# A change to a kernel

A Trainium2 kernel in raw Bass. Each change is traced through the code before it is run; then its result is given, and at the end why.

## The inputs

From the reference program:

~~~python
kernel_name = 'mk_gnn_resnorm_d1_gnn_r64_a9a081'
_drawn_inputs = setup_inputs
def setup_inputs(seed: int=0):
    np.random.seed(seed)
    _w = jnp.asarray
    def _rec_inputs():
        import jax
        import jax.numpy as jnp
        _gk = jax.random.key(seed)
        x = -0.000202 + 1 * jax.random.normal(jax.random.fold_in(_gk, 1), (100000, 64), jnp.float32)
        src = jax.random.randint(jax.random.fold_in(_gk, 2), (50000,), 0, 100000, jnp.int32)
        dst = jax.random.randint(jax.random.fold_in(_gk, 3), (50000,), 0, 100000, jnp.int32)
        _o = jnp.argsort(dst, stable=True)
        src = src[_o]
        dst = dst[_o]
        edge_attr_32 = -8.62073e-06 + 0.999901 * jax.random.normal(jax.random.fold_in(_gk, 12), (50000, 32), jnp.float32)
        return (x, src, dst, edge_attr_32)
    x, src, dst, edge_attr_32 = _rec_inputs()
    def _L0_gnn_setup():
        import jax, jax.numpy as jnp
        import numpy as np
        IN_DIM, E_DIM, OUT_DIM = (64, 32, 64)
        N_NODES, N_EDGES = (100000, 15625)
        NEG_SLOPE = 0.2
        key = jax.random.key(seed)
        ks = jax.random.split(key, 9)
        gain = float(np.sqrt(2.0))
        def xavier(k, shape):
            fan_out, fan_in = shape
            std = gain * np.sqrt(2.0 / (fan_in + fan_out))
            return jax.random.normal(k, shape, dtype=jnp.float32) * std
        nfeats = jax.random.normal(ks[0], (N_NODES, IN_DIM), dtype=jnp.float32)
        efeats = jax.random.normal(ks[1], (N_EDGES, E_DIM), dtype=jnp.float32)
        src = jax.random.randint(ks[2], (N_EDGES,), 0, N_NODES, dtype=jnp.int32)
        dst = jax.random.randint(ks[3], (N_EDGES,), 0, N_NODES, dtype=jnp.int32)
        proj_w = xavier(ks[4], (OUT_DIM, IN_DIM + E_DIM))
        attn_w = xavier(ks[5], (1, 2 * IN_DIM))
        attn_b = jnp.zeros((1,), dtype=jnp.float32)
        apply_w = xavier(ks[6], (OUT_DIM, IN_DIM + OUT_DIM))
        apply_b = jnp.zeros((OUT_DIM,), dtype=jnp.float32)
        return {'nfeats': nfeats, 'efeats': efeats, 'src': src, 'dst': dst, 'proj_w': proj_w, 'attn_w': attn_w, 'attn_b': attn_b, 'apply_w': apply_w, 'apply_b': apply_b}
    _L0_gnn_all = _L0_gnn_setup()
    _L0_gnn_in = {k: v for k, v in _L0_gnn_all.items() if k in ('proj_w', 'attn_w', 'attn_b', 'apply_w', 'apply_b')}
    del _L0_gnn_all
    return {'x': x, 'src': src, 'dst': dst, 'edge_attr_32': edge_attr_32, 'L0_gnn_proj_w': _L0_gnn_in['proj_w'], 'L0_gnn_attn_w': _L0_gnn_in['attn_w'], 'L0_gnn_attn_b': _L0_gnn_in['attn_b'], 'L0_gnn_apply_w': _L0_gnn_in['apply_w'], 'L0_gnn_apply_b': _L0_gnn_in['apply_b']}
def setup_inputs(seed=0):
    import zlib
    import numpy as np
    out = dict(_drawn_inputs(seed))
    spreads = {'L0_gnn_apply_b': (0.0, 0.1)}
    factors = {}
    for name, (base, spread) in spreads.items():
        noise = np.random.default_rng([zlib.crc32(name.encode()), seed]).standard_normal(out[name].shape)
        drawn = base * np.exp(spread * noise) if base else spread * noise
        out[name] = jnp.asarray(drawn.astype(out[name].dtype))
    for name, factor in factors.items():
        out[name] = (out[name] * factor).astype(out[name].dtype)
    return out
~~~

## The kernel

This version passes the check below. Parts that the changes do not touch are left out, as marked.

~~~python
import concourse.bass as bass
from concourse import mybir
from contextlib import ExitStack
FP32, BF16, I32 = mybir.dt.float32, mybir.dt.bfloat16, mybir.dt.int32
ALU, ACT, AX = mybir.AluOpType, mybir.ActivationFunctionType, mybir.AxisListType
P = 128
N_NODES, N_EDGES, F, FE = 100000, 50000, 64, 32
FV = F + FE
NPB = 224
PW = NPB // 2
NW = -(-N_NODES // NPB)
NQ = -(-NW // 4)
LAST_NODES = N_NODES - (NW - 1) * NPB
RING = 12
VRING = 6
NEAR = 6
NSB = -(-NQ // 4)
WC = -(-NSB * 16 // 80) * 16
NWP = 5 * WC
RE = 400
RQ = N_EDGES // RE
OT = 2
NO_NODE = 2 * N_NODES
BIG = 1.0e30
EPS = 1.0e-5
LEAK = 0.2
def gnn_kernel(nc, x, src, dst, ef, proj_w, attn_w, attn_b, apply_w, apply_b, out):
    pair_scratch = nc.dram_tensor("pair_scratch", (NWP, P), BF16, kind="Internal").ap()
    local_scratch = nc.dram_tensor("local_scratch", (NWP, P), BF16, kind="Internal").ap()
    ctx = ExitStack()
    with ctx:
        def sb(name, shape, dt=FP32):
            return ctx.enter_context(nc.sbuf_tensor(name, shape, dt))
        def sem(name):
            return ctx.enter_context(nc.semaphore(name))
        bank = [ctx.enter_context(nc.psum_tensor(f"bank{i}", [P, 512], FP32)) for i in range(8)]
# ... lines 37 to 45 left out
        part_i = sb("part_i", [P, 1], I32)
        part_f = sb("part_f", [P, 1])
        slot_i = sb("slot_i", [P, OT], I32)
        slot = sb("slot", [P, OT])
        pair_col_i = iota_i
        ones_col = sb("ones_col", [P, 1])
# ... lines 52 to 82 left out
        o_valid = sb("o_valid", [P, OT])
        start_row = sb("start_row", [1, NWP], I32)
        chunk_no = sb("chunk_no", [P, 1])
        block_no = sb("block_no", [P, 1])
        block_node = sb("block_node", [P, 1])
        last_node = sb("last_node", [P, 1])
        block_key = sb("block_key", [P, 1])
        chunk_begin = sb("chunk_begin", [P, 1])
        chunk_edge = sb("chunk_edge", [P, 1])
        chunk_node = sb("chunk_node", [P, 1])
        total_i = sb("total_i", [P, 1], I32)
        chunk_i = sb("chunk_i", [P, 2], I32)
        src_now = sb("src_now", [P, 2, 24], I32)
        v_sb = sb("v_sb", [P, VRING, 4, FV])
        x_sb = sb("x_sb", [PW, RING, 4, 2 * F])
        vt_sb = sb("vt_sb", [FV, 2, 4, P])
        xt_sb = sb("xt_sb", [P, RING, 4, PW])
        pair_b = sb("pair_b", [PW, 4, 4 * P], BF16)
        hot_t = sb("hot_t", [PW, 2, 4 * P], BF16)
        sd_rest = sb("sd_rest", [PW, 2, 8])
        sd_parts = sb("sd_parts", [PW, 2, 8, 3], BF16)
        ds_parts = sb("ds_parts", [P, 16, 6])
        dst_score = sb("dst_score", [P, 16])
        logit = sb("logit", [P, 16])
        logit_l = sb("logit_l", [P, 16])
        run_max = sb("run_max", [16, P])
        seg_max = sb("seg_max", [16, P])
        shifted = sb("shifted", [16, P])
        weight = sb("weight", [16, P])
        run_sum = sb("run_sum", [16, P])
        last_sum = sb("last_sum", [16, P])
        seg_sum = sb("seg_sum", [16, P])
        col_rcp = sb("col_rcp", [P, 16])
        alpha = sb("alpha", [P, 3, 16])
        hot = sb("hot", [P, 2, 4, PW])
        y2 = sb("y2", [P, RING, 4, 2, F + 1])
        r_sb = sb("r_sb", [PW, 4, 8, F])
        stats = sb("stats", [PW, 4, 8, 6])
        mean2 = sb("mean2", [PW, 4, 8])
# ... lines 122 to 130 left out
        def sb_early(name, shape, dt=FP32):
            return early.enter_context(nc.sbuf_tensor(name, shape, dt))
# ... lines 133 to 221 left out
        c_weight = sb("c_weight", [PW, 2, P])
        c_sum = sb("c_sum", [PW, 2])
        z_sum = sb("z_sum", [PW, 2])
        z_acc = sb("z_acc", [PW, 2, F])
        c_weight_t = sb("c_weight_t", [P, 2, PW])
        divisor = sb("divisor", [PW, 2])
        inverse = sb("inverse", [PW, 2])
        c_h = sb("c_h", [PW, 2, F])
        c_r = sb("c_r", [PW, 2, F])
        c_stats = sb("c_stats", [PW, 2, 6])
        c_moments = sb("c_moments", [PW, 2, 2])
        c_ln = sb("c_ln", [PW, 2])
        c_rstd = sb("c_rstd", [PW, 2])
        c_out = sb("c_out", [PW, 2, F])
        vt_ps = bank[0][0:FV, :].rearrange("p (w e) -> p w e", w=4)
        xt_ps = bank[1][:, 0:4 * PW].rearrange("p (w n) -> p w n", w=4)
        y_ps = bank[2][:, 0:4 * (F + 1)].rearrange("p (w f) -> p w f", w=4)
        h_ps = [bank[3], bank[4]]
        sd_ps = bank[5][0:PW, :].rearrange("p (r c) -> p r c", r=2)[:, :, 0:8]
        ds_ps = bank[6][:, 0:288].rearrange("p (r w c) -> p r w c", r=3, w=16)
        o_vt_ps = bank[0][0:FV, 0:OT * P]
        o_xt_ps = bank[0][0:F, OT * P:2 * OT * P]
        o_prod_ps = bank[1].rearrange("p (t c) -> p t c", t=OT)
        o_z_ps = bank[2][:, 0:OT * P].rearrange("p (t c) -> p t c", t=OT)
        o_key_ps = bank[5][:, 0:OT * P]
        o_logit_ps = bank[5][:, OT * P:2 * OT * P]
        across_ps = bank[7][:, 0:NWP]
        first_diag = y2[0:WC, RING - 1, :, :, :].rearrange("p w j f -> p (w j f)")[:, 0:NWP]
        across_ones = y2[0:WC, RING - 3, :, :, :].rearrange("p w j f -> p (w j f)")[:, 0:P]
        margin_diag = y2[0:WC, RING - 2, :, :, :].rearrange("p w j f -> p (w j f)")[:, 0:NWP]
        row_ps = bank[7][0:16, 0:P]
        weight_ps = bank[7][:, P:P + 16]
        sum_ps = bank[7][:, P + 16:P + 32]
        s_iota = sem("s_iota")
        s_weights = [sem(f"s_weights{i}") for i in range(11)]
        s_ds = sem("s_ds")
        s_pad = sem("s_pad")
# ... lines 259 to 288 left out
        s_hot_t = sem("s_hot_t")
        s_parts = sem("s_parts")
        s_score = sem("s_score")
        s_dst_part = sem("s_dst_part")
        s_logit = sem("s_logit")
        s_links = sem("s_links")
# ... lines 295 to 357 left out
        FIX_STEPS = 28
        def ge(eng, s, n):
            if not (isinstance(n, int) and n <= 0):
                eng.wait_ge(s, n)
        def part(eng):
            eng.sem_inc(s_parted, 1)
        def quads(eng, step, last_step):
            for q in range(last_step + 1):
                step(q, q % RING, q // RING)
        def all_stored(eng):
            for slot in range(3):
                n = len(range(slot, NQ, 3))
                extra = NW - 4 * (NQ - 1) - 1 if (NQ - 1) % 3 == slot else 0
                eng.wait_ge(s_store[slot], 16 * (n + extra + 1))
        def repair(eng, fix):
            eng.wait_ge(s_total, 1)
            total = eng.value_load(total_i[0:1, 0:1], min_val=0, max_val=2 * NW + N_EDGES // P)
            with eng.If(total > 0):
                with eng.Fori(0, total) as g:
                    fix(g)
        def is_quad(q):
            return not isinstance(q, int) or 0 <= q < NQ
        def is_pair_step(q, j):
            return j % 2 == 0 and is_quad(q - 12)
        def is_batch_step(q, j, lag):
            return (j - lag) % 4 == 3 and (not isinstance(q, int) or 3 <= q - lag < 4 * NSB)
        def slot_round(j, i, lag, ring):
            k = j - lag
            return k % ring, i * (RING // ring) + k // ring + 1
        block = ctx.enter_context(nc.Block())
        @block.sync
        def _(sp):
            def nodes(q, j):
                if isinstance(q, int) and q == NQ - 1:
                    for w in range(NW - 4 * (NQ - 1)):
                        g = 4 * q + w
                        n_here = min(NPB, N_NODES - g * NPB)
                        sp.dma_start(x_sb[0:n_here // 2, j, w, :],
                                     x[g * NPB:g * NPB + n_here, :].rearrange("(p j) f -> p (j f)", j=2)
                                     ).then_inc(s_x[j], 16)
                else:
                    sp.dma_start(x_sb[:, j, :, :],
                                 x[bass.ds(q * (4 * NPB), 4 * NPB), :].rearrange("(w p j) f -> p w (j f)", w=4, j=2)
                                 ).then_inc(s_x[j], 16)
# ... lines 402 to 406 left out
            sp.dma_start(prev_i[1:RQ, :], dst[0:(RQ - 1) * RE].rearrange("(q e) -> q e", e=RE)[:, RE - 1:RE],
                         allow_slow_non_contiguous=True).then_inc(s_weights[1], 16)
            sp.dma_start(proj_sb[:], proj_w).then_inc(s_weights[3], 16)
            sp.dma_start(a2_sb[:], apply_w[:, F:2 * F]).then_inc(s_weights[4], 16)
            sp.dma_start(a1_twice[:, 0:F], apply_w[:, 0:F]).then_inc(s_weights[5], 16)
            sp.dma_start(a1_twice[:, F:2 * F], apply_w[:, 0:F]).then_inc(s_weights[6], 16)
            sp.dma_start(edge_w[0:F, F:F + 1], attn_w[:, 0:F].rearrange("o f -> f o"),
                         allow_slow_non_contiguous=True).then_inc(s_weights[7], 16)
            sp.dma_start(attn_dst[0:F, 0:1], attn_w[:, F:2 * F].rearrange("o f -> f o"),
                         allow_slow_non_contiguous=True).then_inc(s_weights[8], 16)
            sp.dma_start(attn_dst[F:P, 1:2], attn_w[:, F:2 * F].rearrange("o f -> f o"),
                         allow_slow_non_contiguous=True).then_inc(s_weights[8], 16)
            sp.dma_start(attn_b_col[:], attn_b.unsqueeze(0).to_broadcast([P, 1])).then_inc(s_weights[9], 16)
            sp.dma_start(bias_f[:], apply_b.unsqueeze(0).to_broadcast([3, F])).then_inc(s_weights[10], 16)
            for q in range(NEAR):
                nodes(q, q)
            def features(q, j):
                if not is_quad(q):
                    return
                ge(sp, s_tr, q - VRING + 1)
                _, edges = nc.values_load_multi_w_load_instructions(
                    start_row[0:1, bass.ds(q * 4, 4)], engines=[mybir.EngineType.SP], min_val=0, max_val=N_EDGES - P,
                    skip_runtime_bounds_check_because="the row is clamped to N_EDGES - P where it is made")
                for w in range(4):
                    sp.dma_start(v_sb[:, j % VRING, w, F:FV], ef[bass.ds(edges[w], P), :]
                                 ).then_inc(s_ef[j % VRING], 16)
# ... lines 433 to 443 left out
            def load(q, j):
                if not is_quad(q):
                    return
                ge(sp, s_r, q - RING + 1)
                ge(sp, s_tr, q - RING + 1)
                if not isinstance(q, int) or q >= RING - 1:
                    nodes(q, j)
                ge(sp, s_hot_t, q - 3)
                sp.dma_start(pair_b[:, j % 4, :],
                             pair_scratch[bass.ds(q * 4, 4), :].rearrange("w e -> (w e)").unsqueeze(0)
                             .to_broadcast([PW, 4 * P])).then_inc(s_loc[j % 4], 16)
            def step(q, j, i):
# ... lines 456 to 458 left out
                if is_quad(m):
# ... lines 460 to 464 left out
                    if isinstance(m, int) and m == NQ - 1:
                        for w in range(NW - 4 * (NQ - 1)):
                            g = 4 * m + w
                            n_here = min(NPB, N_NODES - g * NPB)
                            sp.dma_start(out[g * NPB:g * NPB + n_here, :].rearrange("(p j) f -> p (j f)", j=2),
                                         out_sb[0:n_here // 2, slot, 2 * w:2 * w + 2, :]
                                         .rearrange("p c f -> p (c f)")).then_inc(s_store[slot], 16)
                    else:
                        sp.dma_start(out[bass.ds(m * (4 * NPB), 4 * NPB), :]
                                     .rearrange("(w p j) f -> p w (j f)", w=4, j=2),
                                     out_sb[:, slot, :, :].rearrange("p (w j) f -> p w (j f)", w=4)
                                     ).then_inc(s_store[slot], 16)
            load(0, 0)
            for q in range(NEAR, RING - 1):
# ... lines 479 to 482 left out
        def _(pool):
# ... lines 484 to 500 left out
            def step(q, j, i):
                if not is_quad(q):
                    return
                if j % 6 == 0:
                    pool.wait_ge(s_src, i * 2 + j // 6 + 1)
                ge(pool, s_tr, q - VRING + 1)
                part(pool)
                for w in range(4):
                    pool.indirect_dma_start(out=v_sb[:, j % VRING, w, 0:F], out_offset=None, in_=x,
                                            in_offset=bass.IndirectOffsetOnAxis(
                                                ap=src_now[:, j // 6, 4 * (j % 6) + w:4 * (j % 6) + w + 1], axis=0)
                                            ).then_inc(s_gath[j % VRING], 16)
# ... lines 513 to 542 left out
            def fix(g):
                pool.wait_ge(s_where, g + 1)
                part(pool)
                edge = pool.value_load(chunk_i[0:1, 0:1], min_val=0, max_val=N_EDGES - P)
                node = pool.value_load(chunk_i[0:1, 1:2], min_val=0, max_val=N_NODES - NPB)
                pool.dma_start(c_src[:], src[bass.ds(edge, P)].unsqueeze(1),
                               allow_slow_non_contiguous=True).then_inc(s_c_src, 16)
                pool.dma_start(c_x[:], x[bass.ds(node, NPB), :].rearrange("(p j) f -> p (j f)", j=2)
                               ).then_inc(s_c_x, 16)
                pool.dma_start(c_v[:, F:FV], ef[bass.ds(edge, P), :]).then_inc(s_c_ef, 16)
                pool.wait_ge(s_c_src, g * 16 + 16)
                part(pool)
                pool.indirect_dma_start(out=c_v[:, 0:F], out_offset=None, in_=x,
                                        in_offset=bass.IndirectOffsetOnAxis(ap=c_src[:, 0:1], axis=0)
                                        ).then_inc(s_c_gath, 16)
                pool.dma_start(c_dst_i[:], dst[bass.ds(edge, P)].unsqueeze(0).to_broadcast([PW, P])
                               ).then_inc(s_c_dst, 16)
                pool.wait_ge(s_c_out, g + 1)
                part(pool)
                all_stored(pool)
                pool.dma_start(out[bass.ds(node, NPB), :].rearrange("(p j) f -> p (j f)", j=2),
                               c_out[:].rearrange("p j f -> p (j f)")).then_inc(s_c_store, 16)
                pool.wait_ge(s_c_store, g * 16 + 16)
                part(pool)
            repair(pool, fix)
        @block.scalar
        def _(act):
            nc.scalar.preload_act_table_set("natural_log_exp_and_others")
            def step(q, j, i):
                m = q - 13
                if is_quad(q):
                    act.wait_ge(s_tr, q + 1)
                    ge(act, s_ys, q - 1)
                    nc.scalar.copy(vt_sb[:, j % 2, :, :], vt_ps)
                    ge(act, s_h, q - RING + 1)
                    nc.scalar.copy(xt_sb[:, j, :, :], xt_ps).then_inc(s_cp, 1)
                    if j % 6 == 5 and not (isinstance(q, int) and q + 7 >= NQ):
                        act.wait_ge(s_setup, 1)
                        nc.scalar.copy(src_now[:, j // 6, :], src_col[:, bass.ds((q + 7) * 4, 24)]).then_inc(s_src, 1)
                def scales():
                    t, at = i * 6 + (j - 12) // 2, (j - 12) % 4
                    act.wait_ge(s_var, t * 3 + 3)
                    nc.scalar.activation(ln_var[:, at:at + 2, :], var64[:, at:at + 2, :], ACT.Ln,
                                         bias=eps_col[0:PW, :], scale=1.0 / F).then_inc(s_ln, 1)
                    act.wait_ge(s_ln, t * 2 + 1)
                    nc.scalar.activation(rstd[:, at:at + 2, :], ln_var[:, at:at + 2, :], ACT.Exp,
                                         scale=-0.5).then_inc(s_ln, 1)
                def normalise():
                    act.wait_ge(s_shift, i * 6 + (j - 13) // 2 + 1)
                    slot, n = slot_round(j, i, 13, 3)
                    act.wait_ge(s_store[slot], 16 * n)
                    for b in range(8):
                        last = nc.scalar.activation(out_sb[:, slot, b, :], r_sb[:, (j - 13) % 4, b, :], ACT.Identity,
                                                    bias=shift[:, (j - 13) % 4, b:b + 1],
                                                    scale=rstd[:, (j - 13) % 4, b:b + 1])
                    last.then_inc(s_norm, 1)
                if isinstance(q, int) and q == NQ + 10:
                    normalise()
                    scales()
                else:
                    if is_pair_step(q, j):
                        scales()
                    if is_quad(m) and not (isinstance(q, int) and m == NQ - 1):
                        normalise()
                if is_batch_step(q, j, 3):
                    k = i * 3 + (j - 6) // 4
                    act.wait_ge(s_soft, k * 6 + 3)
                    ge(act, s_col, k)
                    nc.scalar.activation(weight[:], shifted[:], ACT.Exp).then_inc(s_exp, 1)
                if isinstance(q, int) and q == NQ + 1:
                    act.wait_ge(s_o_tr, 1)
                    nc.scalar.copy(o_vt[:].rearrange("p t e -> p (t e)"), o_vt_ps)
                    nc.scalar.copy(o_xt[:].rearrange("p t e -> p (t e)"), o_xt_ps).then_inc(s_o_cp, 1)
                if isinstance(q, int) and q == NQ + 5:
                    act.wait_ge(s_o_max, 1)
                    nc.scalar.activation(o_weight[:], o_drop[:], ACT.Exp).then_inc(s_o_exp, 1)
                if isinstance(q, int) and q == NQ + 9:
                    act.wait_ge(s_o_var, 1)
                    nc.scalar.activation(o_ln[:], o_moments[:, :, 1], ACT.Ln, bias=eps_col[:]).then_inc(s_o_ln, 1)
# ... lines 622 to 624 left out
            def fix(g):
                act.wait_ge(s_c_max, g + 1)
                nc.scalar.activation(scale[:], drop[:], ACT.Exp)
                for half in range(2):
                    last = nc.scalar.activation(c_exp[:, half, :], c_logit[:, half, :], ACT.Exp,
                                                bias=minus_max[:, half:half + 1])
                last.then_inc(s_c_exp, 1)
                act.wait_ge(s_c_var, g + 1)
                nc.scalar.activation(c_ln[:], c_moments[:, :, 1], ACT.Ln, bias=eps_col[0:PW, :]
                                     ).then_inc(s_c_ln, 1)
                act.wait_ge(s_c_ln, g + 1)
                nc.scalar.activation(c_rstd[:], c_ln[:], ACT.Exp, scale=-0.5).then_inc(s_c_rstd, 1)
            repair(act, fix)
        @block.tensor
        def _(pe):
# ... lines 640 to 646 left out
            pe.wait_ge(s_weights[3], 16)
            nc.tensor.matmul(bank[1][0:FV, 0:F], proj_sb[:], a2_t[:], start=True, stop=True).then_inc(s_ew, 1)
            pe.wait_ge(s_holds, 1)
            for c in range(5):
                nc.tensor.matmul(bank[2][0:WC, c:c + 1], above_last[:, c * WC:(c + 1) * WC], ones_col[0:RQ, :],
                                 start=True, stop=True)
            for c in range(5):
                nc.tensor.matmul(bank[3 + c][0:WC, 0:RE], holds[:, c * WC:(c + 1) * WC], dst_rows[:],
                                 start=True, stop=True).then_inc(s_rows, 1)
            pe.wait_ge(s_first_diag, 1)
            nc.tensor.matmul(across_ps, across_ones, first_diag, start=True, stop=True).then_inc(s_first_row, 1)
            pe.wait_ge(s_srcf, 1)
            for c in range(4):
                nc.tensor.transpose(bank[1][:, c * WC:(c + 1) * WC], win_src[:, c, :], ident[0:WC, 0:WC])
            nc.tensor.transpose(bank[3][:, 0:WC], win_src[:, 4, :], ident[0:WC, 0:WC]).then_inc(s_src_t, 1)
            pe.wait_ge(s_local, 1)
            for c in range(4):
                nc.tensor.transpose(bank[0][:, c * WC:(c + 1) * WC], local[:, c, :], ident[0:WC, 0:WC])
            nc.tensor.transpose(bank[2][:, 0:WC], local[:, 4, :], ident[0:WC, 0:WC]).then_inc(s_loc_t, 1)
            pe.wait_ge(s_setup, 1)
            def step(q, j, i):
                a, b, c = q - 1, q - 2, q - 9
                if q == 3:
                    pe.wait_ge(s_margin, 1)
                    nc.tensor.matmul(across_ps, across_ones, margin_diag, start=True, stop=True
                                     ).then_inc(s_margin_row, 1)
                if is_quad(a):
                    pe.wait_ge(s_cp, a + 1)
                    ge(pe, s_ycp, a)
                    for w in range(4):
                        at = w * (F + 1)
                        nc.tensor.matmul(bank[2][:, at:at + P], vt_sb[:, (j - 1) % 2, w, :], edge_w[:],
                                         start=True, stop=True)
                    ge(pe, s_parts, a * 4 - 2)
                    for w in range(4):
                        at = 256 * ((j - 1) % 2) + 2 * w
                        last = nc.tensor.matmul(bank[5][0:PW, at:at + PW],
                                                xt_sb[:, (j - 1) % RING, w, :], attn_dst[:], start=True, stop=True)
                    last.then_inc(s_ys, 1)
                if is_quad(b):
                    pe.wait_ge(s_parts, b * 4 + 4)
                    pe.wait_ge(s_hot_t, b + 1)
                    kd = (j - 2) // 4 % 3
                    if (j - 2) % 4 == 0:
                        ge(pe, s_dst_part, i * 3 + (j - 2) // 4)
                    for w in range(4):
                        last = nc.tensor.matmul(ds_ps[:, kd, 4 * ((j - 2) % 4) + w, :],
                                                hot_t[:, (j - 2) % 2, w * P:(w + 1) * P],
                                                sd_parts[:, (j - 2) % 2, 2 * w:2 * w + 2, :]
                                                .rearrange("p j t -> p (j t)"), start=True, stop=True)
                    last.then_inc(s_score, 1)
                if is_batch_step(q, j, 3):
                    k = i * 3 + (j - 6) // 4
                    pe.wait_ge(s_logit, k * 4 + 4)
                    ge(pe, s_alpha, k)
                    nc.tensor.transpose(row_ps, logit_l[:], ident[:]).then_inc(s_row, 1)
                if is_batch_step(q, j, 5):
                    k = i * 3 + (j - 8) // 4
                    pe.wait_ge(s_soft, k * 6 + 6)
                    part(pe)
                    nc.tensor.transpose(weight_ps, weight[:], ident[0:16, 0:16])
                    nc.tensor.transpose(sum_ps, seg_sum[:], ident[0:16, 0:16]).then_inc(s_col, 1)
                if is_quad(q):
                    slot, n = slot_round(j, i, 0, VRING)
                    pe.wait_ge(s_gath[slot], n * 64)
                    pe.wait_ge(s_ef[slot], n * 64)
                    ge(pe, s_cp, q)
                    for w in range(4):
                        nc.tensor.transpose(vt_ps[:, w, :], v_sb[:, slot, w, :], ident[:])
                    rows = NW - 4 * (NQ - 1) if isinstance(q, int) and q == NQ - 1 else 1
                    pe.wait_ge(s_x[j], i * 16 + 16 * rows)
                    for w in range(4):
                        last = nc.tensor.transpose(xt_ps[:, w, :], x_sb[:, j, w, :], ident[0:PW, 0:PW])
                    last.then_inc(s_tr, 1)
                if is_quad(c):
                    h = h_ps[(j - 9) % 2]
                    ge(pe, s_r, c - 1)
                    if isinstance(q, int) and c == NQ - 1:
                        pe.wait_ge(s_ycp, NQ)
                    nc.tensor.matmul(h[0:PW, :], ones3[:, 0:PW], bias3[:], start=True, stop=False)
                    for w in range(4):
                        at = w * 2 * F
                        nc.tensor.matmul(h[0:PW, at:at + 2 * F], xt_sb[:, (j - 9) % RING, w, :], node_w[:],
                                         start=False, stop=False)
                        if w == 0:
                            pe.wait_ge(s_hot, c + 1)
                        last = nc.tensor.matmul(h[0:PW, at:at + 2 * F], hot[:, (j - 9) % 2, w, :],
                                                y2[:, (j - 9) % RING, w, :, 0:F],
                                                start=False, stop=(w == 3))
                    last.then_inc(s_h, 1)
                if isinstance(q, int) and q == NQ + 1:
                    pe.wait_ge(s_parts, 4 * NQ)
                    pe.wait_ge(s_o_key, 1)
                    for t in range(OT):
                        last = nc.tensor.transpose(o_key_ps[:, t * P:(t + 1) * P], o_wide[:, t, :], ident[:])
                    last.then_inc(s_o_key_row, 1)
                if isinstance(q, int) and q == NQ:
                    pe.wait_ge(s_cp, NQ)
                    pe.wait_ge(s_o_ef, 16 * OT)
                    pe.wait_ge(s_o_vx, 16 * OT)
                    pe.wait_ge(s_o_x, 16 * OT)
                    for t in range(OT):
                        nc.tensor.transpose(o_vt_ps[:, t * P:(t + 1) * P], o_v[:, t, :], ident[:])
                    for t in range(OT):
                        last = nc.tensor.transpose(o_xt_ps[:, t * P:(t + 1) * P], o_x[:, t, :], ident[:])
                    last.then_inc(s_o_tr, 1)
                if isinstance(q, int) and q == NQ + 2:
                    pe.wait_ge(s_o_cp, 1)
                    for t in range(OT):
                        nc.tensor.matmul(o_prod_ps[:, t, 0:F], o_vt[:, t, :], edge_w[:, 0:F], start=True, stop=True)
                        nc.tensor.matmul(o_prod_ps[:, t, F:F + 1], o_vt[:, t, :], edge_w[:, F:F + 1],
                                         start=True, stop=False)
                        nc.tensor.matmul(o_prod_ps[:, t, F:F + 1], o_xt[:, t, :], attn_dst[0:F, 0:1],
                                         start=False, stop=True)
                        nc.tensor.matmul(o_prod_ps[:, t, F + 1:2 * F + 1], o_xt[:, t, :], node_w[0:F, 0:F],
                                         start=True, stop=False)
                        last = nc.tensor.matmul(o_prod_ps[:, t, F + 1:2 * F + 1], ones3[:, 0:P], bias3[:, 0:F],
                                                start=False, stop=True)
                    last.then_inc(s_o_prod, 1)
                if isinstance(q, int) and q == NQ + 4:
                    pe.wait_ge(s_o_logit, 1)
                    for t in range(OT):
                        last = nc.tensor.transpose(o_logit_ps[:, t * P:(t + 1) * P], o_wide[:, t, :], ident[:])
                    last.then_inc(s_o_logit_row, 1)
                if isinstance(q, int) and q == NQ + 7:
                    pe.wait_ge(s_ycp, NQ)
                    pe.wait_ge(s_o_yw, 1)
                    for t in range(OT):
                        for u in range(OT):
                            last = nc.tensor.matmul(o_z_ps[:, t, 0:F + 1], o_mask[:, u, t * P:(t + 1) * P],
                                                    o_yw[:, u, :], start=(u == 0), stop=(u == OT - 1))
                    last.then_inc(s_o_z, 1)
            quads(pe, step, NQ - 1 + 9)
            pe.wait_ge(s_o_out, 1)
            pe.wait_ge(s_cp, NQ)
            pe.wait_ge(s_parts, 4 * NQ)
            pe.wait_ge(s_r, NQ)
            def fix(g):
                pe.wait_ge(s_c_x, g * 16 + 16)
                nc.tensor.transpose(bank[1][:, 0:PW], c_x[:], ident[0:PW, 0:PW])
                pe.wait_ge(s_c_gath, g * 16 + 16)
                pe.wait_ge(s_c_ef, g * 16 + 16)
                nc.tensor.transpose(bank[1][0:FV, P:2 * P], c_v[:], ident[:]).then_inc(s_c_tr, 1)
                pe.wait_ge(s_c_cp, g + 1)
                nc.tensor.matmul(bank[5][0:PW, 0:P], attn_src_wide[:], c_vt[:], start=True, stop=True)
                nc.tensor.matmul(bank[5][0:PW, P:P + 2], c_xt[:], attn_dst[:, 0:2], start=True, stop=True)
                nc.tensor.matmul(bank[5][:, 256:256 + F], c_vt[:], edge_w[:, 0:F], start=True, stop=True
                                 ).then_inc(s_c_prod, 1)
                nc.tensor.matmul(bank[3][0:PW, 0:2 * F], c_xt[:], node_w[:], start=True, stop=False)
                nc.tensor.matmul(bank[3][0:PW, 0:2 * F], ones3[:, 0:PW], bias3[:, 0:2 * F], start=False, stop=True)
                pe.wait_ge(s_c_weight, g + 1)
                for half in range(2):
                    last = nc.tensor.transpose(bank[1][:, half * PW:(half + 1) * PW], c_weight[:, half, :],
                                               ident[0:PW, 0:PW])
                last.then_inc(s_c_wt, 1)
                pe.wait_ge(s_c_wcp, g + 1)
                for half in range(2):
                    last = nc.tensor.matmul(bank[4][0:PW, half * F:(half + 1) * F], c_weight_t[:, half, :], c_y[:],
                                            start=True, stop=True)
                last.then_inc(s_c_z, 1)
            repair(pe, fix)
        @block.vector
        def _(dve):
            steps = [0]
            def done(ins):
                steps[0] += 1
                ins.then_inc(s_ds, 1)
                dve.wait_ge(s_ds, steps[0])
# ... lines 815 to 822 left out
            dve.wait_ge(s_iota, 7)
            nc.vector.tensor_copy(slot[:], slot_i[:])
            nc.vector.tensor_copy(order[:], order_i[:])
            nc.vector.tensor_copy(node_id[:], node_i[:])
            nc.vector.tensor_copy(base[:], base_i[:])
            nc.vector.tensor_copy(part_f[:], part_i[:])
            nc.vector.tensor_copy(starts[:], iota_i[:])
            for s in range(2):
# ... lines 831 to 871 left out
            for k in range(3):
                last = nc.vector.tensor_scalar(pick[:, k:k + 1], part_f[0:3, :], float(k), None, ALU.is_equal)
            done(last)
            done(nc.vector.tensor_scalar(bias_sum[:], bias_hi[:], pick[:, 0:1], None, ALU.mult))
# ... lines 876 to 989 left out
            def crowded_edges(n):
# ... lines 991 to 998 left out
                elif n == 2:
# ... lines 1000 to 1008 left out
                    done(nc.vector.tensor_scalar(o_wall[:], o_mask[:], -1.0, BIG, ALU.add, ALU.mult))
                    done(nc.vector.scalar_tensor_tensor(o_last[:], slot[:], float(NPB), o_last[:],
                                                        ALU.mult, ALU.is_equal))
                    done(nc.vector.scalar_tensor_tensor(o_last[:], o_dst[:], float(-NO_NODE), o_last[:],
# ... lines 1013 to 1054 left out
            def link():
                dve.wait_ge(s_batch_local, 16)
                done(nc.vector.tensor_tensor(same[:, :, 1:P], batch_local[:, :, 1:P], batch_local[:, :, 0:P - 1],
                                             ALU.is_equal))
                nc.vector.tensor_scalar(apart, same, -1.0, 1.0, ALU.mult, ALU.add)
                done(nc.vector.tensor_scalar(wall, same, -1.0, BIG, ALU.add, ALU.mult))
            def step(q, j, i):
                a, c, e = q - 1, q - 9, q - 10
                if isinstance(q, int) and q == 3:
                    link()
                if q == 4:
                    dve.wait_ge(s_margin_row, 1)
                    nc.vector.tensor_copy(margin_row[:], across_ps)
                if 12 <= q < 92 and q % 5 == 2:
                    chunk_table((q - 7) // 5)
                if 92 <= q < 97:
                    where(done, q - 91)
                def variance(n):
                    if not is_pair_step(q, j):
                        return
                    k, at = i * 6 + (j - 12) // 2, (j - 12) % 4
                    mine = [v[:, at:at + 2, :] for v in (halves, mean2, moment, spread, var64)]
                    if n == 1:
                        st = stats[:, at:at + 2, :, :]
                        upto = min(q - 10, NQ) if isinstance(q, int) else q - 10
                        dve.wait_ge(s_stat, upto)
                        nc.vector.tensor_tensor(mine[0], st[:, :, :, 1], st[:, :, :, 4], ALU.subtract)
                        nc.vector.tensor_tensor(mine[1], st[:, :, :, 1], st[:, :, :, 4], ALU.add)
                        nc.vector.tensor_tensor(mine[2], st[:, :, :, 2], st[:, :, :, 5], ALU.add
                                                ).then_inc(s_var, 1)
                    elif n == 2:
                        dve.wait_ge(s_var, k * 3 + 1)
                        nc.vector.scalar_tensor_tensor(mine[3], mine[0], F / 4.0, mine[0], ALU.mult, ALU.mult
                                                       ).then_inc(s_var, 1)
                    else:
                        dve.wait_ge(s_var, k * 3 + 2)
                        nc.vector.tensor_tensor(mine[4], mine[3], mine[2], ALU.add).then_inc(s_var, 1)
                if j % 2 == 1 and is_quad(q - 13):
                    k, at = i * 6 + (j - 13) // 2, (j - 13) % 4
                    dve.wait_ge(s_ln, k * 2 + 2)
                    nc.vector.scalar_tensor_tensor(shift[:, at:at + 2, :], mean2[:, at:at + 2, :], -0.5,
                                                   rstd[:, at:at + 2, :], ALU.mult, ALU.mult).then_inc(s_shift, 1)
                if is_quad(c):
                    kc, at = (j - 9) // 4, 4 * ((j - 9) % 4)
                    ge(dve, s_h, c - 1)
                    dve.wait_ge(s_alpha, i * 3 + kc + 1)
                    for w in range(4):
                        last = nc.vector.tensor_scalar(hot[:, (j - 9) % 2, w, :], order[:],
                                                       pair_col[:, bass.ds(c * 4 + w, 1)],
                                                       alpha[:, kc % 3, at + w:at + w + 1], ALU.is_equal, ALU.mult)
                    last.then_inc(s_hot, 1)
                variance(1)
                if is_quad(a):
                    slot, n = slot_round(j, i, 1, 4)
                    dve.wait_ge(s_loc[slot], n * 16)
                    ge(dve, s_score, a - 1)
                    nc.vector.tensor_scalar(hot_t[:, (j - 1) % 2, :], pair_b[:, slot, :], part_f[0:PW, :], None,
                                            ALU.is_equal).then_inc(s_hot_t, 1)
                variance(2)
                if is_quad(e):
                    dve.wait_ge(s_h, e + 1)
                    dve.wait_ge(s_norm, e + 1)
                    nc.vector.scalar_tensor_tensor(r_sb[:, (j - 10) % 4, :, :].rearrange("p c f -> p (c f)"),
                                                   h_ps[(j - 10) % 2][0:PW, :], 0.0,
                                                   x_sb[:, (j - 10) % RING, :, :].rearrange("p w f -> p (w f)"),
                                                   ALU.max, ALU.add).then_inc(s_r, 1)
                variance(3)
                part16 = [sd_parts[:, (j - 1) % 2, :, t] for t in range(3)]
                scores = sd_ps[:, (j - 1) % 2, :]
                same_now, apart_now, wall_now = [links_now[:, t, :] for t in range(3)]
                def moments(first, end):
                    if not is_quad(e):
                        return
                    if first == 0:
                        dve.wait_ge(s_r, e + 1)
                    for b in range(first, end):
                        last = nc.vector.bn_stats(stats[:, (j - 10) % 4, b, :], r_sb[:, (j - 10) % 4, b, :])
                    if end == 8:
                        last.then_inc(s_stat, 1)
                def split(n):
                    if not is_quad(a):
                        return
                    if n == 0:
                        dve.wait_ge(s_ys, a + 1)
                        nc.vector.tensor_tensor(y2[:, (j - 1) % RING, :, :, :],
                                                y_ps.unsqueeze(2).to_broadcast([P, 4, 2, F + 1]),
                                                parity[:, bass.ds(a * 4, 4), :].unsqueeze(3)
                                                .to_broadcast([P, 4, 2, F + 1]), ALU.mult).then_inc(s_ycp, 1)
                        nc.vector.tensor_copy(part16[0], scores).then_inc(s_parts, 1)
                        return
                    dve.wait_ge(s_parts, a * 4 + n)
                    if n == 1:
                        nc.vector.tensor_tensor(sd_rest[:, (j - 1) % 2, :], scores, part16[0],
                                                ALU.subtract).then_inc(s_parts, 1)
                    elif n == 2:
                        nc.vector.tensor_copy(part16[1], sd_rest[:, (j - 1) % 2, :]).then_inc(s_parts, 1)
                    else:
                        nc.vector.tensor_tensor(part16[2], sd_rest[:, (j - 1) % 2, :], part16[1],
                                                ALU.subtract).then_inc(s_parts, 1)
                def batch(n):
                    if is_batch_step(q, j, 2):
                        logits(n, i * 3 + (j - 5) // 4)
                    elif is_batch_step(q, j, 3):
                        maxima(n, i * 3 + (j - 6) // 4)
                    elif is_batch_step(q, j, 4):
                        sums(n, i * 3 + (j - 7) // 4)
                    elif is_batch_step(q, j, 5):
                        alphas(n, i * 3 + (j - 8) // 4)
                def logits(n, k):
                    if n == 1:
                        upto = min(q - 1, NQ) if isinstance(q, int) else q - 1
                        dve.wait_ge(s_score, upto)
                        nc.vector.tensor_tensor(ds_parts[:].rearrange("p w (j t) -> p w j t", j=2),
                                                ds_ps[:, (j - 5) // 4 % 3, :, :]
                                                .rearrange("p w (j t) -> p w j t", j=2),
                                                parity[:, bass.ds(k * 16, 16), :].unsqueeze(3)
                                                .to_broadcast([P, 16, 2, 3]), ALU.mult).then_inc(s_dst_part, 1)
                    elif n == 2:
                        dve.wait_ge(s_dst_part, k + 1)
                        nc.vector.tensor_reduce(dst_score[:], ds_parts[:], AX.X, ALU.add).then_inc(s_logit, 1)
                    elif n == 3:
# ... lines 1176 to 1192 left out
                    elif n == 5:
                        dve.wait_ge(s_logit, k * 4 + 3)
                        ge(dve, s_row, k)
                        nc.vector.scalar_tensor_tensor(logit_l[:], logit[:], LEAK, logit[:], ALU.mult, ALU.max
                                                       ).then_inc(s_logit, 1)
# ... lines 1198 to 1210 left out
                def sums(n, k):
# ... lines 1212 to 1219 left out
                    elif n == 3:
                        dve.wait_ge(s_soft, k * 6 + 5)
                        ge(dve, s_col, k)
                        nc.vector.tensor_tensor_scan(seg_sum[:, ::-1], same_now[:, P:0:-1], last_sum[:, ::-1], 0.0,
                                                     ALU.mult, ALU.add).then_inc(s_soft, 1)
                def alphas(n, k):
                    if n == 1:
                        dve.wait_ge(s_col, k + 1)
                        nc.vector.reciprocal(col_rcp[:], sum_ps).then_inc(s_alpha_step, 1)
                    elif n == 2:
                        dve.wait_ge(s_alpha_step, k + 1)
                        nc.vector.tensor_tensor(alpha[:, (j - 8) // 4 % 3, :], weight_ps, col_rcp[:], ALU.mult
                                                ).then_inc(s_alpha, 1)
# ... lines 1233 to 1248 left out
                batch(5)
                if isinstance(q, int) and q == NQ + 11:
                    slot, n = slot_round(j + 1, i, 13, 3)
                    dve.wait_ge(s_shift, NQ // 2)
                    dve.wait_ge(s_store[slot], 16 * n)
                    for b in range(8):
                        last = nc.vector.tensor_scalar(out_sb[:, slot, b, :], r_sb[:, (NQ - 1) % 4, b, :],
                                                       rstd[:, (NQ - 1) % 4, b:b + 1],
                                                       shift[:, (NQ - 1) % 4, b:b + 1], ALU.mult, ALU.add)
# ... lines 1258 to 1268 left out
                def then(ins):
                    fixed[0] += 1
                    ins.then_inc(s_fix, 1)
                    dve.wait_ge(s_fix, g * FIX_STEPS + fixed[0])
# ... lines 1273 to 1353 left out
_INS = ["x", "src", "dst", "edge_attr_32", "L0_gnn_proj_w", "L0_gnn_attn_w", "L0_gnn_attn_b", "L0_gnn_apply_w",
        "L0_gnn_apply_b"]
def kernel(**inputs):
# ... lines 1357 to 1362 left out
    for name in _INS:
        a = _np.ascontiguousarray(inputs[name])
        arrays[f"in_{name}"] = a
        args.append(nc.dram_tensor(f"in_{name}", a.shape, _mybir.dt.from_np(a.dtype), kind="ExternalInput").ap())
    args.append(nc.dram_tensor("out_0", (N_NODES, F), _mybir.dt.float32, kind="ExternalOutput").ap())
# ... lines 1368 to 1371 left out
~~~

## The check

Each version is built for the chip and then run in the instruction-level simulator with its race detector on. The run must end, and the outputs must be finite and agree with the reference within bounds. A version can fail by a data race, a semaphore race, a deadlock, NaN or inf, wrong values, a read of memory that it has not written, or a refusal by the build. The simulator fills memory that was never written with NaN and refuses most reads of bytes that still belong to an earlier tile.

## Change 1, to the kernel above

~~~diff
--- before.py
+++ after.py
@@ -98,9 +98,9 @@
         vt_sb = sb("vt_sb", [FV, 2, 4, P])
         xt_sb = sb("xt_sb", [P, RING, 4, PW])
         pair_b = sb("pair_b", [PW, 4, 4 * P], BF16)
-        hot_t = sb("hot_t", [PW, 2, 4 * P], BF16)
-        sd_rest = sb("sd_rest", [PW, 2, 8])
-        sd_parts = sb("sd_parts", [PW, 2, 8, 3], BF16)
+        hot_t = sb("hot_t", [PW, 4, 4 * P], BF16)
+        sd_rest = sb("sd_rest", [PW, 2, 2, 8])
+        sd_parts = sb("sd_parts", [PW, 4, 8, 3], BF16)
         ds_parts = sb("ds_parts", [P, 16, 6])
         dst_score = sb("dst_score", [P, 16])
         logit = sb("logit", [P, 16])
@@ -237,7 +237,7 @@
         xt_ps = bank[1][:, 0:4 * PW].rearrange("p (w n) -> p w n", w=4)
         y_ps = bank[2][:, 0:4 * (F + 1)].rearrange("p (w f) -> p w f", w=4)
         h_ps = [bank[3], bank[4]]
-        sd_ps = bank[5][0:PW, :].rearrange("p (r c) -> p r c", r=2)[:, :, 0:8]
+        sd_ps = bank[5][0:PW, :].rearrange("p (r c) -> p r c", r=4)[:, :, 0:8]
         ds_ps = bank[6][:, 0:288].rearrange("p (r w c) -> p r w c", r=3, w=16)
         o_vt_ps = bank[0][0:FV, 0:OT * P]
         o_xt_ps = bank[0][0:F, OT * P:2 * OT * P]
@@ -677,24 +677,25 @@
                         at = w * (F + 1)
                         nc.tensor.matmul(bank[2][:, at:at + P], vt_sb[:, (j - 1) % 2, w, :], edge_w[:],
                                          start=True, stop=True)
-                    ge(pe, s_parts, a * 4 - 2)
+                    ge(pe, s_parts, (a // 2 - 2) * 4 + 2)
                     for w in range(4):
-                        at = 256 * ((j - 1) % 2) + 2 * w
+                        at = P * ((j - 1) % 4) + 2 * w
                         last = nc.tensor.matmul(bank[5][0:PW, at:at + PW],
                                                 xt_sb[:, (j - 1) % RING, w, :], attn_dst[:], start=True, stop=True)
                     last.then_inc(s_ys, 1)
-                if is_quad(b):
-                    pe.wait_ge(s_parts, b * 4 + 4)
+                if is_quad(b) and b % 2 == 1:
+                    pe.wait_ge(s_parts, b // 2 * 4 + 4)
                     pe.wait_ge(s_hot_t, b + 1)
-                    kd = (j - 2) // 4 % 3
-                    if (j - 2) % 4 == 0:
-                        ge(pe, s_dst_part, i * 3 + (j - 2) // 4)
-                    for w in range(4):
-                        last = nc.tensor.matmul(ds_ps[:, kd, 4 * ((j - 2) % 4) + w, :],
-                                                hot_t[:, (j - 2) % 2, w * P:(w + 1) * P],
-                                                sd_parts[:, (j - 2) % 2, 2 * w:2 * w + 2, :]
-                                                .rearrange("p j t -> p (j t)"), start=True, stop=True)
-                    last.then_inc(s_score, 1)
+                    kd = b // 4 % 3
+                    if b % 4 == 1:
+                        ge(pe, s_dst_part, b // 4)
+                    for u in (b - 1, b):
+                        for w in range(4):
+                            last = nc.tensor.matmul(ds_ps[:, kd, 4 * (u % 4) + w, :],
+                                                    hot_t[:, u % 4, w * P:(w + 1) * P],
+                                                    sd_parts[:, u % 4, 2 * w:2 * w + 2, :]
+                                                    .rearrange("p j t -> p (j t)"), start=True, stop=True)
+                        last.then_inc(s_score, 1)
                 if is_batch_step(q, j, 3):
                     k = i * 3 + (j - 6) // 4
                     pe.wait_ge(s_logit, k * 4 + 4)
@@ -735,7 +736,7 @@
                                                 start=False, stop=(w == 3))
                     last.then_inc(s_h, 1)
                 if isinstance(q, int) and q == NQ + 1:
-                    pe.wait_ge(s_parts, 4 * NQ)
+                    pe.wait_ge(s_parts, 2 * NQ)
                     pe.wait_ge(s_o_key, 1)
                     for t in range(OT):
                         last = nc.tensor.transpose(o_key_ps[:, t * P:(t + 1) * P], o_wide[:, t, :], ident[:])
@@ -779,7 +780,7 @@
             quads(pe, step, NQ - 1 + 9)
             pe.wait_ge(s_o_out, 1)
             pe.wait_ge(s_cp, NQ)
-            pe.wait_ge(s_parts, 4 * NQ)
+            pe.wait_ge(s_parts, 2 * NQ)
             pe.wait_ge(s_r, NQ)
             def fix(g):
                 pe.wait_ge(s_c_x, g * 16 + 16)
@@ -1107,8 +1108,8 @@
                 if is_quad(a):
                     slot, n = slot_round(j, i, 1, 4)
                     dve.wait_ge(s_loc[slot], n * 16)
-                    ge(dve, s_score, a - 1)
-                    nc.vector.tensor_scalar(hot_t[:, (j - 1) % 2, :], pair_b[:, slot, :], part_f[0:PW, :], None,
+                    ge(dve, s_score, a - 3)
+                    nc.vector.tensor_scalar(hot_t[:, (j - 1) % 4, :], pair_b[:, slot, :], part_f[0:PW, :], None,
                                             ALU.is_equal).then_inc(s_hot_t, 1)
                 variance(2)
                 if is_quad(e):
@@ -1119,8 +1120,9 @@
                                                    x_sb[:, (j - 10) % RING, :, :].rearrange("p w f -> p (w f)"),
                                                    ALU.max, ALU.add).then_inc(s_r, 1)
                 variance(3)
-                part16 = [sd_parts[:, (j - 1) % 2, :, t] for t in range(3)]
-                scores = sd_ps[:, (j - 1) % 2, :]
+                two = (a - 1) // 2 * 2 % 4
+                part16 = [sd_parts[:, two:two + 2, :, t] for t in range(3)]
+                scores = sd_ps[:, two:two + 2, :]
                 same_now, apart_now, wall_now = [links_now[:, t, :] for t in range(3)]
                 def moments(first, end):
                     if not is_quad(e):
@@ -1140,16 +1142,19 @@
                                                 y_ps.unsqueeze(2).to_broadcast([P, 4, 2, F + 1]),
                                                 parity[:, bass.ds(a * 4, 4), :].unsqueeze(3)
                                                 .to_broadcast([P, 4, 2, F + 1]), ALU.mult).then_inc(s_ycp, 1)
+                    if a % 2 == 0:
+                        return
+                    if n == 0:
                         nc.vector.tensor_copy(part16[0], scores).then_inc(s_parts, 1)
                         return
-                    dve.wait_ge(s_parts, a * 4 + n)
+                    dve.wait_ge(s_parts, a // 2 * 4 + n)
                     if n == 1:
-                        nc.vector.tensor_tensor(sd_rest[:, (j - 1) % 2, :], scores, part16[0],
+                        nc.vector.tensor_tensor(sd_rest[:, a // 2 % 2, :, :], scores, part16[0],
                                                 ALU.subtract).then_inc(s_parts, 1)
                     elif n == 2:
-                        nc.vector.tensor_copy(part16[1], sd_rest[:, (j - 1) % 2, :]).then_inc(s_parts, 1)
+                        nc.vector.tensor_copy(part16[1], sd_rest[:, a // 2 % 2, :, :]).then_inc(s_parts, 1)
                     else:
-                        nc.vector.tensor_tensor(part16[2], sd_rest[:, (j - 1) % 2, :], part16[1],
+                        nc.vector.tensor_tensor(part16[2], sd_rest[:, a // 2 % 2, :, :], part16[1],
                                                 ALU.subtract).then_inc(s_parts, 1)
                 def batch(n):
                     if is_batch_step(q, j, 2):
~~~

### Trace

**Step 1. The hunks, in order.**
- SBUF: `hot_t` goes from 2 to 4 slots, `sd_rest` becomes `[PW, 2, 2, 8]`, `sd_parts` goes from 2 to 4 slots.
- `sd_ps`: bank 5 is cut into four 128-column regions instead of two of 256.
- PE score projection: the wait becomes `(a // 2 - 2) * 4 + 2`, and the column becomes `P * ((j - 1) % 4) + 2 * w` in bank 5.
- PE ds matmuls: done for two quads at odd `b`; they touch `s_parts`, `s_hot_t`, `s_dst_part`, `s_score`, bank 6.
- PE at `NQ + 1` and before `fix`: `s_parts` is awaited at `2 * NQ`.
- DVE `hot_t`: wait `a - 3`, slot `(j - 1) % 4`.
- DVE `two`, `part16`, `scores`: a pair of slots.
- DVE `split`: `y2` every quad, the three-part split only at odd `a`, with `s_parts` counted per pair.

**Step 2. Constants and totals.** `NW` = ceil(100000/224) = 447 and `NQ` = 112, which is even. There are 56 pairs with 4 increments each, so `s_parts` ends at 224 = `2 * NQ`. The last odd `a` is 111, at DVE step 112, so both total waits are reachable. `NSB` = 28 and 4·28 = 112, so the batches are whole. `hot_t` grows by 2·512·2 = 2048 bytes per partition, the others by 160. The total cannot be formed from the printed lines.

**Step 3. Shapes and slots.** `quads` passes Python integers, so `a % 2` and `b // 4` are plain numbers. With `RING` = 12, `(j - 1) % 4` equals `a % 4`. For a = 1, 3, 5, `two` is 0, 2, 0, and `two:two + 2` covers quads a-1 and a. `part16`, `scores` and the `sd_rest` slice are all [112, 2, 8]. The widest projection starts at 384 + 6 = 390 and ends at 502, inside 512 columns. Within a region the four writes end at 6 + 112 = 118, below 128, so no neighbour's scores are overwritten. Each pass's later writes start 2 columns on, leaving the first 8 columns right as before.

**Step 4. Can a slot be reused early?** `hot_t` slot a % 4 was last used by quad a-4, whose matmuls are counted by `s_score` = a-3; `ge(dve, s_score, a - 3)` covers it. `sd_parts` for pair p is first overwritten at a = 2p+1. The same step's `hot_t` wait is `s_score` ≥ 2p-2, which is both quads of pair p-2, the former holders. `sd_rest` alternates by pair, and `dve.wait_ge(s_parts, a // 2 * 4 + n)` places each write after the earlier pair's four steps. These close by address.

**Step 5. Can it deadlock?** PE step 3 has b = 1 and waits `s_parts` ≥ 4, made by DVE step 2 (a = 1), which needs `s_ys` ≥ 2 from PE step 2. At that PE step b = 0 is skipped, and the projection comes first. DVE `hot_t` at a = 4 needs `s_score` ≥ 1, given by PE step 3 (two increments), before DVE step 5. A middle batch, q = 9: `logits` waits `s_score` ≥ 8, and PE step 9 has b = 7, which brings it to 8. PE at b = 9 waits `s_dst_part` ≥ 2, from the two batches k = 0 and 1 read at DVE steps 5 and 9. The last pair has b = 111 at PE step 113, within the 121 steps. No cycle appears in the printed lines; parts of `step`, `logits`, `maxima` and `sums` are left out.

**Step 6. Bank 6.** PE writes region `kd` while DVE reads another region in `logits`. Could those meet? At b = 4K+1 the wait `ge(pe, s_dst_part, b // 4)` requires K completed reads, every earlier batch. DVE's read of batch K waits for `s_score` of all four quads, and the next bank write waits for that read. Bank 6 is fully alternated.

**Step 7. Bank 5, by bank rather than by address.** The old wait was `a * 4 - 2` = (a-1)·4 + 2: the copy and the subtraction of quad a-1, DVE's two reads of bank 5, had completed before PE wrote quad a into the same bank. The new wait is pair p-2's two reads, with p = a // 2. Is pair p-1 still being read when PE writes quad a?

Take a = 2, PE step 3. The wait value is (1 - 2)·4 + 2 = -2, so `ge` emits nothing. PE passes `s_cp` ≥ 3 and `ge(pe, s_ycp, a)`, that is `s_ycp` ≥ 2, issues four matmuls into bank 2, then writes bank 5 columns 256 onward, partitions 0–111.

DVE step 2 has a = 1. In `split(0)` the `y2` product raises `s_ycp` to 2, and only after it comes `tensor_copy(part16[0], scores)`, which reads bank 5 columns 0–7 and 128–135. The subtraction reads `scores` again at n = 1. Both reads follow the increment that PE waits for.

**Step 8. Does another wait order them?** In PE step 3 the wait `pe.wait_ge(s_parts, b // 2 * 4 + 4)` would cover both reads, but it stands after the bank 5 matmuls. Earlier in PE's queue, at step 2, b = 0 is even and skipped. In the other direction, the copy waits only on `s_ys` ≥ 2, and the writes for a = 2 bring `s_ys` to 3. `s_cp` comes from ScalarE after PE's transposes, not from the split. Nothing orders the pair.

A middle trip, a = 50, p = 25: the wait is 23·4 + 2 = 94, pair 23's reads. Pair 24's reads make 97 and 98, and again only `s_ycp` ≥ 50 is asked for, raised just before them. At the last even quad, a = 110, the wait is 214, while pair 54's reads make 217 and 218. So this recurs at every even a from 2 on.

For odd a the case closes: at PE step a the previous b = a-2 is odd, and its wait covered pair p-1 completely.

**Step 9. Do disjoint columns excuse it?** The columns differ, but the bank and the partitions (quadrants 0 to 3) are the same. The Trainium skill's PSUM page says a TensorE write beside a VectorE read of one bank and quadrant collides even at different columns, that hardware does not arbitrate, and that the guard must be by bank and quadrant, not address. Hence the four regions give no freedom to overlap. Step 4's address closure is insufficient here.

The two reads lie close to the writes in time: the copy directly follows the `y2` product that releases PE, and the subtraction comes only in a later call. On PE just four matmuls stand between release and the first bank 5 write.

**Step 10. Remaining places.** `o_key_ps` also lies in bank 5, but waits for `s_parts` ≥ 224, all reads. `s_score` and `s_parts` each have one incrementing engine, so the new counts mix no foreign increments. All operands keep legal engines and memories.

**Step 11. Weighing.** Address reuse, counts and progress hold. The one fault is the relaxed bank 5 wait: from quad 2 on, PE writes the bank while DVE's copy and subtraction of the preceding pair are unordered with it. The missing order holds on every schedule; actual overlap depends on timing. The forecast is a PSUM bank conflict reported as a data race.

Verdict before the run: it fails with a data race (chance of passing: 10 in 100).

### Result

The version failed with a data race.

~~~text
PsumBankConflict: PSUM bank conflict (core 0): PE WRITE(bank5) and the earlier DVE READ(bank5) both use PSUM bank 5, partitions 0-31, and nothing orders them: the earlier instruction is DVE instruction #90 and engine PE is only synchronized with DVE instructions through #88.
Prior Instruction I-12821 : DVE TensorTensor wait:S[s_parts]>=1 out=[dt.float32@sd_rest_set:[[32, 112], [1, 16]]] in=[dt.float32@bank5_set:[[512, 112], [128, 2], [1, 8]], dt.bfloat16@sd_parts_set:[[96, 112], [3, 16]]] op=AluOpType.subtract  update:S[s_parts]++1
Current Instruction I-8070 :  PE Matmult out=[dt.float32@bank5_set+256:[[512, 112], [1, 112]]] in=[dt.float32@attn_dst_set:[[112, 128], [1, 112]], dt.float32@xt_sb_set+896:[[5376, 128], [1, 112]]] start_tensor_calc=True stop_tensor_calc=True tile_size=(128, 128) tile_position=(0, 0) 
~~~

## Trying a fix

Step 7 found it: the PE write at `bank5_set+256`, with `xt_sb_set+896`, is quad a = 2; the DVE subtraction waiting `s_parts` >= 1 is pair 0's second read. `(a // 2 - 2) * 4 + 2` counts one pair too few; both reads make 2.

~~~diff
--- before.py
+++ after.py
@@ -678,5 +678,5 @@
                         nc.tensor.matmul(bank[2][:, at:at + P], vt_sb[:, (j - 1) % 2, w, :], edge_w[:],
                                          start=True, stop=True)
-                    ge(pe, s_parts, (a // 2 - 2) * 4 + 2)
+                    ge(pe, s_parts, (a // 2 - 1) * 4 + 2)
                     for w in range(4):
                         at = P * ((j - 1) % 4) + 2 * w
~~~

At a = 2 PE now waits for `s_parts` >= 2, and at a = 110 for 218, so both reads of the preceding pair precede the write. DVE gives these counts one step earlier, needing only `s_ys` >= a, so no cycle appears; the later wait at odd `b` already asks for more. Bank 6 and slot reuse hold by count. Left-out users of `s_parts` or `s_score` and the SBUF total remain the risk. Chance of passing: 88 in 100.

The patched version passed the check.

The pass confirms that waiting for the preceding pair's two reads is enough here; the patched version was not run on a chip. The patch cures the fault and gives up only the overlap of those reads with the next bank 5 write. "needing only `s_ys` >= a" is false: the same DVE step also waits on `s_loc[slot]` and, from a = 4, on `s_score`. The left-out users feared in the forecast did not fail the run.

## Why change 1 failed

The deciding rule is the one on the Trainium skill's PSUM page: order accesses by bank and quadrant, because disjoint columns of one bank still collide. Before the change `ge(pe, s_parts, a * 4 - 2)` protected these lines by covering the previous quad's two reads. By that page, wherever the two accesses overlap on a chip, the run ends with a collision error and the read mostly returns wrong data.

The trace in hindsight. The verdict before the run was right, and steps 7, 8 and 9, which decided it, hold. The result settles step 8's question for quad 2: nothing orders the pair. The copy that the trace also named is equally unordered in the code but is not in the message. The later even quads of step 8 follow from the same arithmetic and were not shown by the failing run, which stopped at the first pair. Step 5 rested partly on left-out lines and said so; the patched version ran to its end, which bears out its finding of no cycle. The trace named no second fault, and the patched version showed none.

To carry over. When a PSUM buffer gets more column regions inside one bank and a wait is relaxed to match, check that this wait or another still orders the access against every other engine's access to the same bank and quadrants, not only to the reused columns.
